# Setup of the general fallback pass moved from its own block into the flag-guarded branch of the main block

A Trainium2 kernel in raw Bass, reviewed for correctness before it was run.

## The reference

~~~python
import numpy as np
import jax
import jax.numpy as jnp
def _softmax(x, axis=-1):
    return jax.nn.softmax(x, axis=axis)
def _gelu(x):
    return jax.nn.gelu(x, approximate=True)
def _silu(x):
    return jax.nn.silu(x)
def _sigmoid(x):
    return jax.nn.sigmoid(x)
def _layernorm(x, axis=-1, eps=1e-05):
    m = jnp.mean(x, axis=axis, keepdims=True)
    v = jnp.var(x, axis=axis, keepdims=True)
    return (x - m) / jnp.sqrt(v + eps)
def _scatter_add(tgt, idx, src, axis=0):
    return tgt.at[idx].add(src)
def _segment_sum(src, seg, n):
    return jax.ops.segment_sum(src, seg, n)
kernel_name = 'mk_conv_preact_d2_conv_nchw256_r4_3fde74'
def setup_inputs(seed: int=0):
    np.random.seed(seed)
    _w = jnp.asarray
    def _rec_inputs():
        import jax
        import jax.numpy as jnp
        _gk = jax.random.key(seed)
        x = -0.0002091 + 1 * jax.random.normal(jax.random.fold_in(_gk, 1), (32, 64, 56, 56), jnp.float32)
        return x
    x = _rec_inputs()
    def _L0_conv_setup():
        import jax, jax.numpy as jnp
        import numpy as np
        from jax import lax
        EPS = 1e-05
        NEG_SLOPE = 0.01
        @jax.custom_vjp
        def bin_active(x):
            return jnp.sign(x)
        def _ba_fwd(x):
            return (jnp.sign(x), x)
        def _ba_bwd(x, g):
            scale = jnp.where((x >= 1.0) | (x <= -1.0), 0.01, 1.0)
            return (g * scale,)
        bin_active.defvjp(_ba_fwd, _ba_bwd)
        def channel_shuffle(x, groups=2):
            n, c, h, w = x.shape
            x = x.reshape(n, groups, c // groups, h, w)
            x = jnp.swapaxes(x, 1, 2)
            return x.reshape(n, c, h, w)
        def gconv3x3(x, w, stride=1, groups=2):
            return lax.conv_general_dilated(x, w, window_strides=(stride, stride), padding=((1, 1), (1, 1)), feature_group_count=groups, dimension_numbers=('NCHW', 'OIHW', 'NCHW'))
        def batchnorm_train(x, gamma, beta):
            mean = jnp.mean(x, axis=(0, 2, 3), keepdims=True)
            var = jnp.var(x, axis=(0, 2, 3), keepdims=True)
            xn = (x - mean) * lax.rsqrt(var + EPS)
            return xn * gamma[None, :, None, None] + beta[None, :, None, None]
        def leaky_relu(x):
            return jnp.where(x >= 0, x, NEG_SLOPE * x)
        key = jax.random.key(seed)
        ks = jax.random.split(key, 3)
        in_planes, planes = (64, 32)
        x = jax.random.normal(ks[0], (32, in_planes, 56, 56), dtype=jnp.float32)
        w1 = jax.random.normal(ks[1], (planes, in_planes // 2, 3, 3), dtype=jnp.float32) * 0.05
        w2 = jax.random.normal(ks[2], (planes, 2 * planes // 2, 3, 3), dtype=jnp.float32) * 0.05
        g1 = jnp.ones((planes,), jnp.float32)
        b1 = jnp.zeros((planes,), jnp.float32)
        g2 = jnp.ones((2 * planes,), jnp.float32)
        b2 = jnp.zeros((2 * planes,), jnp.float32)
        g3 = jnp.ones((planes,), jnp.float32)
        b3 = jnp.zeros((planes,), jnp.float32)
        return {'x': x, 'w1': w1, 'w2': w2, 'g1': g1, 'b1': b1, 'g2': g2, 'b2': b2, 'g3': g3, 'b3': b3}
    _L0_conv_all = _L0_conv_setup()
    _L0_conv_in = {k: v for k, v in _L0_conv_all.items() if k in ('w1', 'w2', 'g1', 'b1', 'g2', 'b2', 'g3', 'b3')}
    del _L0_conv_all
    def _L1_conv_setup():
        import jax, jax.numpy as jnp
        import numpy as np
        C = 64
        G = 8
        K = 9
        DWK = 3
        OFFSET_SCALE = 1.0
        N, H, W = (8, 16, 16)
        key = jax.random.key(seed)
        ks = jax.random.split(key, 6)
        def init(k, shape, fan):
            return jax.random.normal(k, shape, jnp.float32) * fan ** (-0.5)
        return {'x': jax.random.normal(ks[0], (N, C, H, W), jnp.float32), 'dw_w': init(ks[1], (C, 1, DWK, DWK), DWK * DWK), 'dw_b': jnp.zeros((C,), jnp.float32), 'om_w': init(ks[2], (G * K * 3, C), C) * 0.01, 'om_b': jnp.zeros((G * K * 3,), jnp.float32), 'vp_w': init(ks[3], (C, C), C), 'vp_b': jnp.zeros((C,), jnp.float32), 'op_w': init(ks[4], (C, C), C)}
    _L1_conv_all = _L1_conv_setup()
    _L1_conv_in = {k: v for k, v in _L1_conv_all.items() if k in ('dw_w', 'dw_b', 'om_w', 'om_b', 'vp_w', 'vp_b', 'op_w')}
    del _L1_conv_all
    return {'x': x, 'L0_conv_w1': _L0_conv_in['w1'], 'L0_conv_w2': _L0_conv_in['w2'], 'L0_conv_g1': _L0_conv_in['g1'], 'L0_conv_b1': _L0_conv_in['b1'], 'L0_conv_g2': _L0_conv_in['g2'], 'L0_conv_b2': _L0_conv_in['b2'], 'L0_conv_g3': _L0_conv_in['g3'], 'L0_conv_b3': _L0_conv_in['b3'], 'L1_conv_dw_w': _L1_conv_in['dw_w'], 'L1_conv_dw_b': _L1_conv_in['dw_b'], 'L1_conv_om_w': _L1_conv_in['om_w'], 'L1_conv_om_b': _L1_conv_in['om_b'], 'L1_conv_vp_w': _L1_conv_in['vp_w'], 'L1_conv_vp_b': _L1_conv_in['vp_b'], 'L1_conv_op_w': _L1_conv_in['op_w']}
def reference(x, L0_conv_w1, L0_conv_w2, L0_conv_g1, L0_conv_b1, L0_conv_g2, L0_conv_b2, L0_conv_g3, L0_conv_b3, L1_conv_dw_w, L1_conv_dw_b, L1_conv_om_w, L1_conv_om_b, L1_conv_vp_w, L1_conv_vp_b, L1_conv_op_w):
    import jax
    import jax.numpy as jnp
    def _L0_conv_ref(x, w1, w2, g1, b1, g2, b2, g3, b3):
        import jax, jax.numpy as jnp
        import numpy as np
        from jax import lax
        EPS = 1e-05
        NEG_SLOPE = 0.01
        @jax.custom_vjp
        def bin_active(x):
            return jnp.sign(x)
        def _ba_fwd(x):
            return (jnp.sign(x), x)
        def _ba_bwd(x, g):
            scale = jnp.where((x >= 1.0) | (x <= -1.0), 0.01, 1.0)
            return (g * scale,)
        bin_active.defvjp(_ba_fwd, _ba_bwd)
        def channel_shuffle(x, groups=2):
            n, c, h, w = x.shape
            x = x.reshape(n, groups, c // groups, h, w)
            x = jnp.swapaxes(x, 1, 2)
            return x.reshape(n, c, h, w)
        def gconv3x3(x, w, stride=1, groups=2):
            return lax.conv_general_dilated(x, w, window_strides=(stride, stride), padding=((1, 1), (1, 1)), feature_group_count=groups, dimension_numbers=('NCHW', 'OIHW', 'NCHW'))
        def batchnorm_train(x, gamma, beta):
            mean = jnp.mean(x, axis=(0, 2, 3), keepdims=True)
            var = jnp.var(x, axis=(0, 2, 3), keepdims=True)
            xn = (x - mean) * lax.rsqrt(var + EPS)
            return xn * gamma[None, :, None, None] + beta[None, :, None, None]
        def leaky_relu(x):
            return jnp.where(x >= 0, x, NEG_SLOPE * x)
        x = channel_shuffle(x, 2)
        xa, xb = jnp.split(x, 2, axis=1)
        x1 = bin_active(x)
        x1 = gconv3x3(x1, w1, stride=1, groups=2)
        x1 = leaky_relu(x1)
        x2 = batchnorm_train(x1, g1, b1)
        x3 = jnp.concatenate((x2 + xa, xb), axis=1)
        x3 = batchnorm_train(x3, g2, b2)
        x3 = channel_shuffle(x3, 2)
        x4 = bin_active(x3)
        x4 = gconv3x3(x4, w2, stride=1, groups=2)
        x4 = leaky_relu(x4)
        x4 = batchnorm_train(x4, g3, b3)
        x5a, x5b = jnp.split(x3, 2, axis=1)
        return jnp.concatenate((x4 + x5a, x5b), axis=1)
    def _L1_conv_ref(x, dw_w, dw_b, om_w, om_b, vp_w, vp_b, op_w):
        import jax, jax.numpy as jnp
        import numpy as np
        C = 64
        G = 8
        K = 9
        DWK = 3
        OFFSET_SCALE = 1.0
        N, H, W = (8, 16, 16)
        n, c, h, w = x.shape
        cg = c // G
        L = h * w
        xf = x.transpose(0, 2, 3, 1).reshape(n, L, c)
        value = (xf @ vp_w.T + vp_b).reshape(n, L, G, cg)
        om_in = jax.lax.conv_general_dilated(x, dw_w, (1, 1), 'SAME', feature_group_count=c, dimension_numbers=('NCHW', 'OIHW', 'NCHW')) + dw_b[None, :, None, None]
        om = om_in.transpose(0, 2, 3, 1).reshape(n, L, c) @ om_w.T + om_b
        om = om.reshape(n, h, w, G, K * 3)
        off = om[..., :2 * K].reshape(n, h, w, G, K, 2) * OFFSET_SCALE
        mask = om[..., 2 * K:]
        d = jnp.arange(-1, 2, dtype=jnp.float32)
        dy, dx = jnp.meshgrid(d, d, indexing='ij')
        base = jnp.stack([dy.ravel(), dx.ravel()], -1)
        py = jnp.arange(h, dtype=jnp.float32).reshape(1, h, 1, 1, 1) + base[:, 0].reshape(1, 1, 1, 1, K) + off[..., 0]
        px = jnp.arange(w, dtype=jnp.float32).reshape(1, 1, w, 1, 1) + base[:, 1].reshape(1, 1, 1, 1, K) + off[..., 1]
        y0 = jnp.floor(py)
        x0 = jnp.floor(px)
        ty = py - y0
        tx = px - x0
        y0i = y0.astype(jnp.int32)
        x0i = x0.astype(jnp.int32)
        def gather(yi, xi, wgt):
            valid = (yi >= 0) & (yi < h) & (xi >= 0) & (xi < w)
            idx = jnp.clip(yi, 0, h - 1) * w + jnp.clip(xi, 0, w - 1)
            idx = idx.transpose(0, 1, 2, 4, 3).reshape(n, L * K, G)[..., None]
            g = jnp.take_along_axis(value, idx, axis=1)
            g = g.reshape(n, h, w, K, G, cg).transpose(0, 1, 2, 4, 3, 5)
            return g * (wgt * valid)[..., None]
        sampled = gather(y0i, x0i, (1 - ty) * (1 - tx)) + gather(y0i, x0i + 1, (1 - ty) * tx) + gather(y0i + 1, x0i, ty * (1 - tx)) + gather(y0i + 1, x0i + 1, ty * tx)
        out = jnp.einsum('nhwgk,nhwgkc->nhwgc', mask, sampled)
        out = out.reshape(n, L, c) @ op_w.T
        return out.reshape(n, h, w, c).transpose(0, 3, 1, 2)
    def _gn(v, G=32, eps=1e-05):
        B_, C_, H_, W_ = v.shape
        g = v.reshape(B_, G, C_ // G, H_, W_)
        m = jnp.mean(g, axis=(2, 3, 4), keepdims=True)
        s = jnp.var(g, axis=(2, 3, 4), keepdims=True)
        return ((g - m) / jnp.sqrt(s + eps)).reshape(v.shape)
    def _ln_c(v, eps=1e-06):
        m = jnp.mean(v, axis=1, keepdims=True)
        s = jnp.var(v, axis=1, keepdims=True)
        return (v - m) / jnp.sqrt(s + eps)
    def _ln_t(v, eps=1e-05):
        m = jnp.mean(v, axis=-1, keepdims=True)
        s = jnp.var(v, axis=-1, keepdims=True)
        return (v - m) / jnp.sqrt(s + eps)
    def _to_tokens(v):
        B_, C_, H_, W_ = v.shape
        return v.reshape(B_, C_, H_ * W_).transpose(0, 2, 1)
    def _from_tokens(t, like):
        B_, C_, H_, W_ = like.shape
        return t.transpose(0, 2, 1).reshape(B_, C_, H_, W_)
    x = x + _L0_conv_ref(_gn(x), L0_conv_w1, L0_conv_w2, L0_conv_g1, L0_conv_b1, L0_conv_g2, L0_conv_b2, L0_conv_g3, L0_conv_b3)
    x = x + _L1_conv_ref(_gn(x), L1_conv_dw_w, L1_conv_dw_b, L1_conv_om_w, L1_conv_om_b, L1_conv_vp_w, L1_conv_vp_b, L1_conv_op_w)
    return x
_drawn_inputs = setup_inputs
def setup_inputs(seed=0):
    import zlib
    import numpy as np
    out = dict(_drawn_inputs(seed))
    spreads = {'L0_conv_g1': (1.0, 0.2),
     'L0_conv_b1': (0.0, 0.8),
     'L0_conv_g2': (1.0, 0.2),
     'L0_conv_b2': (0.0, 0.1),
     'L0_conv_g3': (1.0, 0.2),
     'L0_conv_b3': (0.0, 0.1),
     'L1_conv_dw_b': (0.0, 0.8),
     'L1_conv_om_b': (0.0, 0.1),
     'L1_conv_vp_b': (0.0, 0.637)}
    factors = {'L1_conv_dw_w': 3.491, 'L1_conv_om_w': 3.482}
    for name, (base, spread) in spreads.items():
        noise = np.random.default_rng([zlib.crc32(name.encode()), seed]).standard_normal(out[name].shape)
        drawn = base * np.exp(spread * noise) if base else spread * noise
        out[name] = jnp.asarray(drawn.astype(out[name].dtype))
    for name, factor in factors.items():
        out[name] = (out[name] * factor).astype(out[name].dtype)
    return out
~~~

## The kernel before

This version passed the check below.

Parts that the change does not touch are left out, as marked.

~~~python
from contextlib import ExitStack
import numpy as np
import concourse.bass as bass
from concourse import mybir
f32 = mybir.dt.float32
i32 = mybir.dt.int32
bf16 = mybir.dt.bfloat16
ALU = mybir.AluOpType
ACT = mybir.ActivationFunctionType
AX = mybir.AxisListType
H = W = 56
HW = H * W
C = 64
CO = 32
S = 2
HH = H // 2
HALF = HH * W
TAPS = 9
PARTS = 3
CR = 7
NCH = HH // CR
CN = CR * W
PW = W + 2
NXB = 3
EPS = 1e-5
SLOPE = 0.01
BN_F = 6
G = 8
GK = G * TAPS
OMC = 3 * GK
LANES = 128
BR = 4
NT = H // BR
TN = BR * W
PIECES = 4
PIECE = HW // PIECES
BN3 = 448
BNP = PIECE // 2
BANK = 512
XL = 64
GS = 4
CT = 5
RT = 5
BAND = CT * BR * RT * 2
PC = BR * RT * 2
LINE = GS * 12 * PC + PC
SEEN = 12 * PC
QB = 36
QC = 64
VSLOT = 7
TP = 2 * W
TILES = HW // TP
VP = W + 5
# ... lines 54 to 58 left out
def l0_passes(nc, x, w1t, w2t, par, con, l1_d, l2_d, x3_d, ab3, pairs):
    ctx = ExitStack()
    with ctx:
        def sb(name, shape, dt=f32):
            return ctx.enter_context(nc.sbuf_tensor(name, shape, dt))
        def sem(name):
            return ctx.enter_context(nc.semaphore(name))
# ... lines 66 to 92 left out
        cv = [ctx.enter_context(nc.psum_tensor(f"cv{c}", [128, 512], f32)) for c in range(NCH)]
        ps = ctx.enter_context(nc.psum_tensor("ps", [128, 512], f32))
        NX = 4 * 16
        NS = 4 * 16
# ... lines 97 to 137 left out
        with nc.Block() as block:
# ... lines 139 to 157 left out
            def _(pool):
# ... lines 159 to 164 left out
                pool.wait_ge(cleared, 1)
            @block.vector
            def _(dve):
                then = steps(dve, w_split)
# ... lines 169 to 181 left out
        conv_ok, evac_ok, leaky_ok, cross_ok, used_ok = map(sem, ("conv_ok", "evac_ok", "leaky_ok", "cross_ok", "used_ok"))
        with nc.Block() as block:
            @block.sync
            def _(sp):
                def signs(p, u):
# ... lines 187 to 210 left out
                for u in range(2):
                    sp.wait_ge(l1_out[u], 16 * (pairs // 2))
            @block.vector
            def _(dve):
                def channel_stats(p, i, u):
# ... lines 216 to 271 left out
            def _(pool):
                def rstd(p, u):
                    pool.wait_ge(var_ok, p + 1)
                    pool.tensor_tensor(gs[:, u, 2, :], gs[:, u, 1, :], eps[:, :], ALU.add).then_inc(eps_ok, 1)
                    pool.wait_ge(eps_ok, p + 1)
                    pool.tensor_tensor(gs[:, u, 2, :], gs[:, u, 2, :], half[:, :], ALU.pow).then_inc(rstd_ok, 1)
# ... lines 278 to 324 left out
        ML, EL, MA, EA, ELA, MB, EB = range(7)
        AV = 8
        V1, COV, V2A, V2B, R1, R2A, R2B, SCA, SCB, A1, T0, T1, KA, KB, ALPHA = range(16, 31)
        with nc.Block() as block:
            @block.vector
            def _(dve):
                then = steps(dve, fold)
# ... lines 332 to 394 left out
            def _(pool):
                def rstd(out, var):
                    pool.tensor_scalar(sc[:, out:out + 1], sc[:, var:var + 1], EPS, None, ALU.add).then_inc(beps_ok, 1)
                    n[0] += 1
                    pool.wait_ge(beps_ok, n[0])
# ... lines 400 to 413 left out
        NL = 2 * 16
        with nc.Block() as block:
            @block.sync
            def _(sp):
                def load_l1(p, u):
# ... lines 419 to 457 left out
                for u in range(2):
                    sp.wait_ge(x3_out[u], NX * (pairs // 2))
                    sp.wait_ge(l2_out[u], NL * (pairs // 2))
            @block.vector
            def _(dve):
                def x3a(p, i, u):
# ... lines 464 to 533 left out
        M3, E3, V3, R3, A3, K3 = range(6)
        with nc.Block() as block:
            @block.vector
            def _(dve):
                then = steps(dve, fold3)
# ... lines 539 to 560 left out
            def _(pool):
                pool.wait_ge(var3_ok, 1)
                pool.tensor_scalar(sc[:, R3:R3 + 1], sc[:, V3:V3 + 1], EPS, None, ALU.add).then_inc(eps3_ok, 1)
                pool.wait_ge(eps3_ok, 1)
                pool.tensor_tensor(sc[:, R3:R3 + 1], sc[:, R3:R3 + 1], half[:, 0:1], ALU.pow).then_inc(rstd3_ok, 1)
def l1_pass(nc, x, x3_d, l2_d, ab3, flag, con3, wts3, omb, vpb, w_d, v_d, out, pairs):
    ctx = ExitStack()
    with ctx:
        def sb(name, shape, dt=f32):
            return ctx.enter_context(nc.sbuf_tensor(name, shape, dt))
        def sem(name):
            return ctx.enter_context(nc.semaphore(name))
        def pm(name, cols):
            return ctx.enter_context(nc.psum_tensor(name, [128, cols], f32))
        N = NT * pairs
        cst = sb("cst", [128, 2, 128])
        wts = sb("wts", [128, W3])
        ombt = sb("ombt", [LANES, OMC])
        vbt = sb("vbt", [LANES, 2, C])
        smat = sb("smat", [128, CT, 128])
        y = sb("y", [128, 2, HW])
        x3h = sb("x3h", [128, 2, PIECE])
        l2h = sb("l2h", [128, 2, PIECE])
        xp = sb("xp", [128, PW * PW + 8])
        omin = sb("omin", [128, 2, BR, XL])
        dwt = sb("dwt", [128, 2, TAPS, TN])
# ... lines 587 to 598 left out
        g3 = sb("g3", [128, 4])
        eps = sb("eps3", [128, 2])
        spare = sb("spare3", [128, 1])
        minus1 = sb("minus1", [LANES, 1])
# ... lines 603 to 608 left out
        mh = mh_p[:, 0:3 * TAPS * BR * G].rearrange("p (a w z) -> p a w z", a=3, w=TAPS)
        image = xp[:, 0:PW * PW].rearrange("p (r w) -> p r w", w=PW)
        omw = wts[:, 0:OMC]
        vpw = wts[:, OMC:OMC + C]
        dww = wts[:, OMC + 3 * C:OMC + 3 * C + TAPS]
        dwb = wts[:, OMC + 3 * C + TAPS:W3]
        con_in, cleared3, band_clear, shifts, lines_in = map(sem, ("con3_in", "cleared3", "band_clear", "shifts", "lines_in"))
        with nc.Block() as block:
            @block.sync
            def _(sp):
                sp.dma_start(cst[:, :, :], con3).then_inc(con_in, 16)
                sp.dma_start(wts[:, :], wts3).then_inc(con_in, 16)
                sp.dma_start(ombt[:, :], omb).then_inc(con_in, 16)
                for k in range(2):
                    sp.dma_start(vbt[:, k, :], vpb).then_inc(con_in, 16)
                sp.wait_ge(band_clear, 1)
                for u in range(2):
                    sp.dma_start(w_d[u, :].rearrange("(l z) -> l z", z=LINE), abuf[:, u, 0, 0:LINE]).then_inc(lines_in, 16)
                sp.wait_ge(con_in, 5 * 16)
                sp.wait_ge(lines_in, 2 * 16)
            @block.vector
            def _(dve):
                dve.memset(abuf[:, :, :, :], 0.0).then_inc(band_clear, 1)
                dve.memset(smat[:, :, :], 0.0).then_inc(shifts, 1)
                dve.wait_ge(con_in, 5 * 16)
                dve.wait_ge(shifts, 1)
                for e in range(CT):
                    c = 2 - e
                    lo, hi = max(0, c), min(W, W + c)
                    for s in range(S):
                        ins = dve.tensor_copy(smat[:, e, XL * s + lo:XL * s + hi], cst[:, 1, XL * s + lo - c:XL * s + hi - c])
                ins.then_inc(shifts, 1)
                dve.wait_ge(shifts, 2)
            @block.gpsimd
            def _(pool):
                pool.memset(xp[:, :], 0.0)
                pool.memset(omin[:, :, :, :], 0.0)
                pool.memset(vbd[:, :, :, :, :, :, :], 0.0)
                pool.memset(l2h[:, :, :], 0.0)
                pool.memset(eps[:, 0:1], EPS)
                pool.memset(eps[:, 1:2], -0.5)
                pool.memset(minus1[:, :], -1.0)
                pool.memset(far[:, :], 0.0).then_inc(cleared3, 1)
# ... lines 652 to 664 left out
        vb_in = [sem(f"vb_in{u}") for u in range(VSLOT)]
        out_ok = [sem(f"out_ok{k}") for k in range(PIECES)]
        ENDS = [(PIECE * (k + 1) - 1) // TN for k in range(PIECES)]
        LOAD_AT = {2: (1, 2), 4: (1, 3), 9: (2, 0), 12: (2, 1)}
        HALVES = 2 * PIECES
        STATS_AT, GROUPS_AT = 7, 8
        NORM_ROWS = H // 4
        STORE_AT = {6: (0, 0), 9: (0, 1), 13: (0, 2), 2: (1, 3)}
# ... lines 673 to 680 left out
        def phase(i, j):
            return NT * i + j + 5
        with nc.Block() as block:
            @block.sync
            def _(sp):
                def load_piece(q, k):
                    at = slice(PIECE * k, PIECE * (k + 1))
                    wait(sp, y_ok, 2 * (PIECES * q + k - 1))
                    sp.sem_inc(passed)
                    wait(sp, out_ok[k], 16 * (q - 1))
                    sp.sem_inc(passed)
                    sp.dma_start(y[:, bass.ts(q % 2, 1), at].rearrange("p a f -> p (a f)"),
# ... lines 693 to 698 left out
                def store_piece(q, k):
# ... lines 700 to 702 left out
                    sp.dma_start(out.rearrange("(q s) c f -> q (s c) f", s=S)[bass.ts(q, 1), :, at].rearrange("a p f -> (a p) f"),
                                 y[:, bass.ts(q % 2, 1), at].rearrange("p a f -> p (a f)")).then_inc(out_ok[k], 16)
                def read_weights(i, j):
                    u = j % 2
# ... lines 707 to 721 left out
                def read_values(i, j):
# ... lines 723 to 727 left out
                    for g in range(GS):
                        src = bass.AP(rows.tensor, rows.offset + BR * 2 * G * g, [[BR * C, 32], [32 * BR * C, 2 * S], [1, BR * 2 * G]])
                        to = vbd[g:g + 125:4, :, :, j % VSLOT, g, :, :].rearrange("p s b c z -> p (s b) (c z)")
                        sp.dma_start(to, src).then_inc(vb_in[j % VSLOT], 16)
                def step(i, j, first, last):
                    n = near(i, j, 2, first, last)
# ... lines 734 to 759 left out
                for k in range(PIECES):
                    sp.wait_ge(out_ok[k], 16 * pairs)
            @block.vector
            def _(dve):
                def sum_half(q, h):
# ... lines 765 to 773 left out
                    dve.wait_ge(y_ok, HALVES * q + h + 1)
                    dve.tensor_copy(spare[:, :], cst[:, 0, 0:1])
                    dve.bn_stats(bn3[:, h, :], yh).then_inc(bn3_ok, 1)
                def channel_stats(q):
# ... lines 778 to 785 left out
                def group_stats(q):
# ... lines 787 to 790 left out
                    dve.tensor_tensor(g3[:, 1:2], g3[:, 1:2], misc[:, 481:482], ALU.add).then_inc(vr3_ok, 1)
                    return dve.tensor_copy(spare[:, :], cst[:, 0, 0:1])
                def copy_values(i, j):
                    u = j % 2
                    wait(dve, v_out[u], 16 * turn(i, j))
                    for h in range(2):
                        at = TN + 2 * C * h
                        ins = dve.tensor_tensor(
                            vsb[:, u, :, :, 4 * h:4 * h + 4].rearrange("p g c a -> p a g c"),
                            misc[:, at:at + 2 * C].rearrange("p (a g c) -> p a g c", g=GS, c=G),
                            vbt[:, :, :].rearrange("p k (b g c) -> p (k b) g c", g=GS, c=G), ALU.add)
                    return ins
                def copy_om(i, j):
                    dve.wait_ge(om_ready, NT * i + j + 1)
                    dve.tensor_tensor(
                        oms[:, j % 2, :, :].rearrange("q w (k g) -> q w k g", g=G),
                        om_p[:, :].rearrange("q (k z) -> q k z", k=BR)[:, :, 0:OMC].rearrange("q k (w g) -> q w k g", g=G),
                        ombt[:, :].rearrange("q (w g) -> q w g", g=G).unsqueeze(2).broadcast_to([LANES, 3 * TAPS, BR, G]),
                        ALU.add).then_inc(om_ok, 1)
                def mask_hats(i, j):
# ... lines 811 to 871 left out
            def _(pool):
                def deviation(q):
                    pool.wait_ge(vr3_ok, q + 1)
                    wait(pool, xp_ok, 4 * q)
                    pool.tensor_tensor(g3[:, 2:3], g3[:, 1:2], eps[:, 0:1], ALU.add).then_inc(ep3_ok, 1)
                    pool.wait_ge(ep3_ok, q + 1)
                    pool.tensor_tensor(g3[:, 2:3], g3[:, 2:3], eps[:, 1:2], ALU.pow).then_inc(rs3_ok, 1)
                    pool.wait_ge(rs3_ok, q + 1)
                    pool.tensor_tensor(g3[:, 3:4], g3[:, 0:1], g3[:, 2:3], ALU.mult).then_inc(nb3_ok, 1)
# ... lines 881 to 999 left out
            def _(pe):
                def groups(q):
                    pe.wait_ge(rh3_ok, q + 1)
                    return pe.matmul(misc[:, 480:482], cst[:, 0, :], rh3[:, :], start=True, stop=True)
                def value_row(i, j, k, s):
                    at = (BR * j + k + 1) * PW + 1
                    to = TN + C * k
                    return pe.matmul(misc[64 - 64 * s:128 - 64 * s, to:to + C], xp[64 * s:64 * s + 64, at:at + XL],
                                     vpw[64 * s:64 * s + 64, :], start=True, stop=True)
                def offset_row(i, j, k, s):
# ... lines 1010 to 1012 left out
                def project(i, j):
                    pe.wait_ge(accs_ok, NT * i + j + 1)
                    pe.sem_inc(carried)
                    for h, s in ((0, 0), (1, 1), (1, 0), (0, 1)):
                        mm = pe.matmul(misc[64 * s:64 * s + 64, TN // 2 * h:TN // 2 * (h + 1)],
                                       wts[64 * s:64 * s + 64, OMC + C * (1 + s):OMC + C * (2 + s)],
                                       accs[64 * s:64 * s + 64, j % 2, TN // 2 * h:TN // 2 * (h + 1)], start=True, stop=True)
                    return mm
# ... lines 1021 to 1056 left out
                def windows(i, j):
# ... lines 1058 to 1060 left out
                    for e in range(CT):
                        terms = [(a, b) for a in range(3) for b in range(3) if 2 - (a + b - 2) == e]
                        to = BANK * (e // 3) + 160 * (e % 3)
                        for n, (a, b) in enumerate(terms):
                            mm = pe.matmul(win_p[:, to:to + 160], smat[:, e, :],
                                           pr[:, j % 2, 0:RT, a, b, :].rearrange("p r (k g) -> p k r g", g=G),
                                           start=n == 0, stop=n == len(terms) - 1)
# ... lines 1068 to 1109 left out
def flag_far(nc, far, flag, total_p):
    with ExitStack() as ctx:
        total = ctx.enter_context(nc.sbuf_tensor("far_total", [LANES, 2], f32))
        summed, joined, flagged = (ctx.enter_context(nc.semaphore(n)) for n in ("far_summed", "far_joined", "far_flagged"))
        with nc.Block() as block:
            @block.vector
            def _(dve):
                dve.memset(total[:, 1:2], 1.0)
# ... lines 1118 to 1125 left out
def general_pass(nc, x, x3_d, l2_d, ab3, flag, con3, wts3, omb, vpb, places, vpad, out, samples):
    with ExitStack() as ctx:
        def sb(name, shape, dt=f32):
            return ctx.enter_context(nc.sbuf_tensor(name, shape, dt))
        def sem(name):
            return ctx.enter_context(nc.semaphore(name))
        cst = sb("g_cst", [128, 2, 128])
        wts = sb("g_wts", [128, W3])
        ombt = sb("g_omb", [TP, OMC])
        vbt = sb("g_vpb", [TP, C])
        plc = sb("g_places", [TP, 3, GK])
        zero = sb("g_zero", [VP, VP * C // G])
        y = sb("g_y", [C, HW])
        x3s = sb("g_x3", [C, HW])
        l2s = sb("g_l2", [C, HW])
        xp = sb("g_xp", [C, PW, PW])
        omin = sb("g_omin", [C, HW])
        bn = sb("g_bn", [C, HW // BN3, BN_F])
        mv = sb("g_mv", [C, 2])
        rh = sb("g_rh", [C, 2])
        gst = sb("g_gst", [C, 4])
        eps = sb("g_eps", [C, 2])
        spare = sb("g_spare", [C, 1])
        stage = sb("g_stage", [C, 2, TP])
# ... lines 1150 to 1159 left out
        wt = sb("g_wt", [TP, 4, GK])
        place = sb("g_place", [TP, 4, GK])
        idx = sb("g_idx", [TP, 4, GK], i32)
        got = sb("g_got", [TP, 4, GK, C // G])
        acc = sb("g_acc", [TP, C])
        acct = sb("g_acct", [C, TP])
        ps = [ctx.enter_context(nc.psum_tensor(f"g_ps{k}", [128, BANK], f32)) for k in range(4)]
        st_p, v_p, om_p, o_p = ps
        omw = wts[0:C, 0:OMC]
        vpw = wts[0:C, OMC:OMC + C]
        opw = wts[0:C, OMC + C:OMC + 3 * C]
        dww = wts[0:C, OMC + 3 * C:OMC + 3 * C + TAPS]
        dwb = wts[0:C, OMC + 3 * C + TAPS:W3]
        con_in, zeroed, ready, padded = map(sem, ("g_con_in", "g_zeroed", "g_ready", "g_padded"))
        in_ok, x1_ok, bn_ok, rh_ok, st_ok, var_ok, dev_ok, out_ok = map(sem, (
            "g_in", "g_x1", "g_bn", "g_rh", "g_st", "g_var", "g_dev", "g_out"))
        pool_ok, pre_ok, tile_ok, carrier = map(sem, ("g_pool", "g_pre", "g_tile", "g_carrier"))
        vst_ok, v_ready, vs_ok, v_in = map(sem, ("g_vst", "g_v_ready", "g_vs_ok", "g_v_in"))
        ost_ok, om_ready, idx_ok, got_in, got_ok, acc_ok, t_ready, t_ok, o_ready, y_ok = map(sem, (
            "g_ost", "g_om_ready", "g_idx", "g_got_in", "g_got_ok", "g_acc_ok", "g_t_ready", "g_t_ok", "g_o_ready", "g_y"))
        def chain(eng, done, start):
            n = [0]
            def then(ins):
                n[0] += 1
                ins.then_inc(done, 1)
                eng.wait_ge(done, start + n[0])
            return then, n
        with nc.Block() as block:
            @block.sync
            def _(sp):
                for to, fr in ((cst[:, :, :], con3), (wts[:, :], wts3), (ombt[:, :], omb[0:TP, :]),
                               (vbt[:, :], vpb[0:TP, :])):
                    sp.dma_start(to, fr).then_inc(con_in, 16)
                sp.dma_start(plc[:, :, :], places).then_inc(out_ok, 16)
                sp.wait_ge(zeroed, 1)
                for g in range(G):
                    sp.dma_start(vpad[g * VP * VP:(g + 1) * VP * VP, :].rearrange("(r w) c -> r (w c)", r=VP),
                                 zero[:, :]).then_inc(padded, 16)
                sp.wait_ge(con_in, 4 * 16)
                sp.wait_ge(out_ok, 16)
                sp.wait_ge(padded, G * 16)
            @block.vector
            def _(dve):
                dve.memset(zero[:, :], 0.0).then_inc(zeroed, 1)
                dve.memset(l2s[:, :], 0.0)
                dve.memset(xp[:, :, :], 0.0)
                dve.memset(eps[:, 0:1], EPS)
                dve.memset(eps[:, 1:2], -0.5).then_inc(ready, 1)
                dve.wait_ge(ready, 1)
        PRE = 2 + 4 + 3 + TAPS
        TILE = 15
        with nc.Block() as block:
            @block.sync
            def _(sp):
                far = sp.value_load(flag[0:1, 0:1], min_val=0, max_val=1)
                with sp.If(far > 0):
                    with sp.Fori(0, samples) as n:
                        one = bass.ts(n, 1)
                        sp.wait_ge(con_in, 4 * 16)
                        sp.wait_ge(out_ok, 16 * n + 16)
                        sp.dma_start(y[:, :], x[one, :, :].rearrange("a c f -> (a c) f")).then_inc(in_ok, 16)
                        sp.dma_start(x3s[:, :], x3_d[one, :, :].rearrange("a c f -> (a c) f")).then_inc(in_ok, 16)
                        sp.dma_start(l2s[0:CO, :], l2_d[one, :, :].rearrange("a c f -> (a c) f")).then_inc(in_ok, 16)
                        with sp.Fori(0, TILES) as t:
                            sp.wait_ge(vs_ok, TILES * n + t + 1)
                            for r in range(2):
                                sp.dma_start(
                                    vpad.rearrange("(g r w) c -> r w g c", g=G, r=VP)[bass.ds(2 * t + r + 2, 1), 2:2 + W, :, :].rearrange("a w g c -> (a w) g c"),
                                    vs[W * r:W * (r + 1), :].rearrange("p (g c) -> p g c", g=G)).then_inc(v_in, 16)
                        sp.wait_ge(y_ok, TILES * (n + 1))
                        sp.dma_start(out[one, :, :].rearrange("a c f -> (a c) f"), y[:, :]).then_inc(out_ok, 16)
                    sp.wait_ge(out_ok, 16 * samples + 16)
                sp.wait_ge(con_in, 4 * 16)
            @block.vector
            def _(dve):
                def x1_and_norm(n):
                    then, used = chain(dve, pre_ok, PRE * n)
                    dve.wait_ge(in_ok, 48 * (n + 1))
                    then(dve.scalar_tensor_tensor(out=y[:, :], in0=y[:, :], scalar=ab3[0:C, 1:2], in1=x3s[:, :],
                                                  op0=ALU.add, op1=ALU.add))
                    then(dve.scalar_tensor_tensor(out=y[:, :], in0=l2s[:, :], scalar=ab3[0:C, 0:1], in1=y[:, :],
                                                  op0=ALU.mult, op1=ALU.add))
                    for c in range(HW // BN3):
                        b = dve.bn_stats(bn[:, c, :], y[:, BN3 * c:BN3 * (c + 1)])
                    then(b)
                    dve.tensor_copy(spare[:, :], bn[:, 0, 0:1])
                    then(dve.bn_aggr(mv[:, :], bn[:, :, :].rearrange("p c f -> p (c f)")))
                    dve.tensor_copy(rh[:, 0:1], mv[:, 0:1])
                    then(dve.tensor_tensor(rh[:, 1:2], mv[:, 0:1], mv[:, 0:1], ALU.mult))
                    dve.tensor_tensor(rh[:, 1:2], rh[:, 1:2], mv[:, 1:2], ALU.add).then_inc(rh_ok, 1)
                    dve.wait_ge(st_ok, n + 1)
                    then(dve.tensor_scalar(gst[:, 0:1], st_p[0:C, 0:1], -1.0, None, ALU.mult))
                    then(dve.tensor_tensor(gst[:, 1:2], st_p[0:C, 0:1], gst[:, 0:1], ALU.mult))
                    dve.tensor_tensor(gst[:, 1:2], gst[:, 1:2], st_p[0:C, 1:2], ALU.add).then_inc(var_ok, 1)
                    dve.wait_ge(dev_ok, n + 1)
                    image = y[:, :].rearrange("p (r w) -> p r w", w=W)
                    then(dve.tensor_scalar(xp[:, 1:1 + H, 1:1 + W], image, gst[:, 2:3], gst[:, 3:4], ALU.mult, ALU.add))
                    conv = omin[:, :].rearrange("p (r w) -> p r w", w=W)
                    then(dve.tensor_scalar(conv, xp[:, 0:H, 0:W], dww[:, 0:1], dwb, ALU.mult, ALU.add))
                    for k in range(1, TAPS):
                        then(dve.scalar_tensor_tensor(out=conv, in0=xp[:, k // 3:k // 3 + H, k % 3:k % 3 + W],
                                                      scalar=dww[:, k:k + 1], in1=conv, op0=ALU.mult, op1=ALU.add))
                    then(dve.tensor_copy(base[:, :, :], plc[:, 0:2, :]))
                    dve.tensor_copy(spare[:, :], eps[:, 0:1])
                    assert used[0] == PRE, used
                def values(T, t):
                    dve.tensor_scalar(stage[:, 0, :].rearrange("p (r w) -> p r w", w=W), xp[:, bass.ds(2 * t + 1, 2), 1:1 + W],
                                      1.0, None, ALU.mult).then_inc(vst_ok, 1)
                    dve.wait_ge(v_ready, T + 1)
                    dve.tensor_tensor(vs[:, :], v_p[0:TP, 0:C], vbt[:, :], ALU.add).then_inc(vs_ok, 1)
                    dve.wait_ge(v_in, 32 * T + 32)
                    dve.tensor_copy(spare[:, :], eps[:, 0:1])
                def tile(T, t):
                    then, used = chain(dve, tile_ok, TILE * T)
# ... lines 1274 to 1276 left out
                    dve.wait_ge(om_ready, T + 1)
                    then(tt(oms[:, :], om_p[0:TP, 0:OMC], ombt[:, :], ALU.add))
                    then(tt(pos[:, :, :], base[:, :, :], oms[:, 0:2 * GK].rearrange("p (a k) -> p a k", a=2), ALU.add))
                    then(ts(pos[:, :, :], pos[:, :, :], -2.0, float(H + 1), ALU.max, ALU.min))
# ... lines 1281 to 1286 left out
                    ts(rest[:, :, :], frac[:, :, :], -1.0, 1.0, ALU.mult, ALU.add)
                    then(ts(low[:, :, :], low[:, :, :], -2.0, float(H + 1), ALU.max, ALU.min))
                    tt(mk[:, 0, :], oms[:, 2 * GK:OMC], rest[:, 0, :], ALU.mult)
                    tt(mk[:, 1, :], oms[:, 2 * GK:OMC], frac[:, 0, :], ALU.mult)
                    then(ts(place[:, 0, :], low[:, 0, :], float(VP), None, ALU.mult))
                    for a in range(2):
                        tt(wt[:, 2 * a, :], mk[:, a, :], rest[:, 1, :], ALU.mult)
                        tt(wt[:, 2 * a + 1, :], mk[:, a, :], frac[:, 1, :], ALU.mult)
                    then(tt(place[:, 0, :], place[:, 0, :], low[:, 1, :], ALU.add))
                    then(tt(place[:, 0, :], place[:, 0, :], plc[:, 2, :], ALU.add))
                    for c, at in ((1, 1), (2, VP), (3, VP + 1)):
                        ins = ts(place[:, c, :], place[:, 0, :], float(at), None, ALU.add)
                    then(ins)
                    dve.tensor_copy(idx[:, :, :], place[:, :, :]).then_inc(idx_ok, 1)
                    dve.wait_ge(got_ok, T + 1)
                    then(tt(got[:, :, :, :], got[:, :, :, :], wt[:, :, :].unsqueeze(3).broadcast_to([TP, 4, GK, C // G]), ALU.mult))
                    dve.tensor_reduce(acc[:, :], got[:, :, :, :].rearrange("p a (k g) c -> p (g c) (a k)", g=G), AX.X,
                                      ALU.add).then_inc(acc_ok, 1)
                    dve.wait_ge(t_ready, T + 1)
                    dve.tensor_copy(acct[:, :], o_p[0:C, 0:TP]).then_inc(t_ok, 1)
                    dve.wait_ge(o_ready, T + 1)
                    yt = y[:, :].rearrange("p (a f) -> p a f", f=TP)[:, bass.ts(t, 1), :]
                    then(tt(yt, yt, st_p[0:C, 0:TP].rearrange("p (a f) -> p a f", a=1), ALU.add))
                    dve.tensor_copy(spare[:, :], y[:, 0:1]).then_inc(y_ok, 1)
                    assert used[0] == TILE, used
                far = dve.value_load(flag[0:1, 0:1], min_val=0, max_val=1)
                with dve.If(far > 0):
                    with dve.Fori(0, samples) as n:
                        x1_and_norm(n)
                        with dve.Fori(0, TILES) as t:
                            values(TILES * n + t, t)
                        with dve.Fori(0, TILES) as t:
                            tile(TILES * n + t, t)
                dve.wait_ge(ready, 1)
            @block.gpsimd
            def _(pool):
                far = pool.value_load(flag[0:1, 0:1], min_val=0, max_val=1)
                with pool.If(far > 0):
                    with pool.Fori(0, samples) as n:
                        then, used = chain(pool, pool_ok, 2 * n)
                        pool.wait_ge(var_ok, n + 1)
                        then(pool.tensor_tensor(gst[:, 2:3], gst[:, 1:2], eps[:, 0:1], ALU.add))
                        then(pool.tensor_tensor(gst[:, 2:3], gst[:, 2:3], eps[:, 1:2], ALU.pow))
                        pool.tensor_tensor(gst[:, 3:4], gst[:, 0:1], gst[:, 2:3], ALU.mult).then_inc(dev_ok, 1)
                        pool.wait_ge(v_in, 32 * TILES * (n + 1))
                        pool.sem_inc(carrier)
                        with pool.Fori(0, TILES) as t:
                            pool.wait_ge(idx_ok, TILES * n + t + 1)
                            pool.sem_inc(carrier)
                            for k in range(GK):
                                for c in range(4):
                                    pool.indirect_dma_start(out=got[:, c, k, :], out_offset=None, in_=vpad,
                                                            in_offset=bass.IndirectOffsetOnAxis(ap=idx[:, c, k:k + 1], axis=0)).then_inc(got_in, 16)
                            pool.wait_ge(got_in, 16 * 4 * GK)
                            pool.sem_inc(got_ok)
                            pool.inc_swdge_sem([got_in], [16 * 4 * GK], mode="sub")
                pool.wait_ge(ready, 1)
            @block.tensor
            def _(pe):
                far = pe.value_load(flag[0:1, 0:1], min_val=0, max_val=1)
                with pe.If(far > 0):
                    with pe.Fori(0, samples) as n:
                        pe.wait_ge(rh_ok, n + 1)
                        pe.matmul(st_p[:, 0:2], cst[0:C, 0, :], rh[:, :], start=True, stop=True).then_inc(st_ok, 1)
                        with pe.Fori(0, TILES) as t:
                            pe.wait_ge(vst_ok, TILES * n + t + 1)
                            pe.matmul(v_p[0:TP, 0:C], stage[:, 0, :], vpw, start=True, stop=True).then_inc(v_ready, 1)
                        with pe.Fori(0, TILES) as t:
                            T = TILES * n + t
                            pe.wait_ge(ost_ok, T + 1)
                            pe.matmul(om_p[0:TP, 0:OMC], stage[:, 1, :], omw, start=True, stop=True).then_inc(om_ready, 1)
                            pe.wait_ge(acc_ok, T + 1)
                            pe.matmul(o_p[0:C, 0:TP], acc[:, :], cst[0:TP, 1, 0:TP], start=True, stop=True).then_inc(t_ready, 1)
                            pe.wait_ge(t_ok, T + 1)
                            pe.matmul(st_p[:, 0:TP], opw, acct[:, :], start=True, stop=True).then_inc(o_ready, 1)
                pe.wait_ge(ready, 1)
def program(nc, x, w1t, w2t, par, con, con3, wts3, omb, vpb, places, out):
    samples = x.shape[0]
    pairs = samples // S
    l1_d = nc.dram_tensor("l1_scratch", [pairs, 128, HALF], f32).ap()
    l2_d = nc.dram_tensor("l2_scratch", [pairs, S * CO, HW], f32).ap()
    x3_d = nc.dram_tensor("x3_scratch", [samples, C, HW], f32).ap()
    w_d = nc.dram_tensor("weight_scratch", [2, LANES * LINE], f32).ap()
    v_d = nc.dram_tensor("rows_scratch", [2, LANES * BR * C], f32).ap()
    vpad = nc.dram_tensor("value_scratch", [G * VP * VP, C // G], f32).ap()
    with nc.sbuf_tensor("ab3", [128, 2], f32) as ab3, nc.sbuf_tensor("flag", [1, 1], i32) as flag:
        l0_passes(nc, x, w1t, w2t, par, con, l1_d, l2_d, x3_d, ab3, pairs)
        l1_pass(nc, x, x3_d, l2_d, ab3, flag, con3, wts3, omb, vpb, w_d, v_d, out, pairs)
        l2_s = l2_d.rearrange("q (s c) f -> (q s) c f", s=S)
        general_pass(nc, x, x3_d, l2_s, ab3, flag, con3, wts3, omb, vpb, places, vpad, out, samples)
def kernel(x, L0_conv_w1, L0_conv_w2, L0_conv_g1, L0_conv_b1, L0_conv_g2, L0_conv_b2, L0_conv_g3, L0_conv_b3,
           L1_conv_dw_w, L1_conv_dw_b, L1_conv_om_w, L1_conv_om_b, L1_conv_vp_w, L1_conv_vp_b, L1_conv_op_w):
    import concourse.bacc as bacc
    from concourse.bass_utils import run_bass_kernel_spmd
    samples = x.shape[0]
    at = np.arange(128)
    par = np.zeros((128, 8), np.float32)
    for col, v in ((G1, L0_conv_g1), (B1, L0_conv_b1), (G2A, L0_conv_g2[:CO]), (G2B, L0_conv_g2[CO:]),
                   (B2A, L0_conv_b2[:CO]), (B2B, L0_conv_b2[CO:]), (G3, L0_conv_g3), (B3, L0_conv_b3)):
        par[:, col] = v[at % CO]
    h, s, o = at // 64, at // CO % S, at % CO
    con = np.zeros((128, 3, 128), np.float32)
    con[:, 0] = 0.25 * ((s[:, None] == s) & (o[:, None] // 4 == o // 4) & (o[:, None] % 2 == o % 2))
# ... lines 1390 to 1396 left out
    om_b = np.concatenate([yx_b, om_b[:, 2 * TAPS:].T.reshape(GK)])
    wts3 = np.zeros((128, W3), np.float32)
    for s in range(S):
        r = slice(C * s, C * (s + 1))
        wts3[r, 0:OMC] = om.T
        wts3[r, OMC:OMC + C] = L1_conv_vp_w.T
        wts3[r, OMC + C * (1 + s):OMC + C * (2 + s)] = L1_conv_op_w.T
        wts3[r, OMC + 3 * C:OMC + 3 * C + TAPS] = L1_conv_dw_w.reshape(C, TAPS)
        wts3[r, W3 - 1] = L1_conv_dw_b
    con3 = np.zeros((128, 2, 128), np.float32)
    con3[:, 0, :] = 0.5 * (at[:, None] // 2 == at[None, :] // 2)
    con3[:, 1, :] = np.eye(128)
    lane, tap, group = np.arange(TP)[:, None], np.arange(GK) // G, np.arange(GK) % G
    places = np.zeros((TP, 3, GK), np.float32)
    places[:, 0] = lane // W + tap // 3 - 1
    places[:, 1] = lane % W + tap % 3 - 1
    places[:, 2] = group * VP * VP + 2 * VP + 2
    arrays = dict(
        x=x.reshape(samples, C, HW),
        w1t=L0_conv_w1.transpose(1, 2, 3, 0).reshape(CO, TAPS, CO),
        w2t=L0_conv_w2.transpose(1, 2, 3, 0).reshape(CO // 2, 2, TAPS, CO).transpose(1, 0, 2, 3),
        par=par, con=con, con3=con3, wts3=wts3,
        omb=np.tile(om_b[None], (LANES, 1)), vpb=np.tile(L1_conv_vp_b[None], (LANES, 1)), places=places)
    nc = bacc.Bacc("TRN2", target_bir_lowering=False, num_devices=1)
    args = []
    for name in arrays:
        arrays[name] = np.ascontiguousarray(arrays[name])
        args.append(nc.dram_tensor(name, arrays[name].shape, mybir.dt.from_np(arrays[name].dtype), kind="ExternalInput").ap())
    out = nc.dram_tensor("out", (samples, C, HW), f32, kind="ExternalOutput").ap()
# ... lines 1426 to 1429 left out
~~~

## The change

The general deformable-sampling pass is only needed when some offset leaves the range the fast pass handles, which `flag` reports. Its setup (constant loads, zero fills and the zeroing of the padded value scratch in DRAM) ran on every call in a separate block. The change puts that setup inside each engine's `If(far > 0)`, so the usual call skips the DMAs, the memsets and one block boundary. The barrier that separated setup from use is replaced by the existing semaphores plus an SP wait on `ready`.

~~~diff
--- before.py
+++ after.py
@@ -1183,40 +1183,29 @@
                 n[0] += 1
                 ins.then_inc(done, 1)
                 eng.wait_ge(done, start + n[0])
             return then, n
-        with nc.Block() as block:
-            @block.sync
-            def _(sp):
-                for to, fr in ((cst[:, :, :], con3), (wts[:, :], wts3), (ombt[:, :], omb[0:TP, :]),
-                               (vbt[:, :], vpb[0:TP, :])):
-                    sp.dma_start(to, fr).then_inc(con_in, 16)
-                sp.dma_start(plc[:, :, :], places).then_inc(out_ok, 16)
-                sp.wait_ge(zeroed, 1)
-                for g in range(G):
-                    sp.dma_start(vpad[g * VP * VP:(g + 1) * VP * VP, :].rearrange("(r w) c -> r (w c)", r=VP),
-                                 zero[:, :]).then_inc(padded, 16)
-                sp.wait_ge(con_in, 4 * 16)
-                sp.wait_ge(out_ok, 16)
-                sp.wait_ge(padded, G * 16)
-            @block.vector
-            def _(dve):
-                dve.memset(zero[:, :], 0.0).then_inc(zeroed, 1)
-                dve.memset(l2s[:, :], 0.0)
-                dve.memset(xp[:, :, :], 0.0)
-                dve.memset(eps[:, 0:1], EPS)
-                dve.memset(eps[:, 1:2], -0.5).then_inc(ready, 1)
-                dve.wait_ge(ready, 1)
         PRE = 2 + 4 + 3 + TAPS
         TILE = 15
         with nc.Block() as block:
             @block.sync
             def _(sp):
                 far = sp.value_load(flag[0:1, 0:1], min_val=0, max_val=1)
                 with sp.If(far > 0):
+                    for to, fr in ((cst[:, :, :], con3), (wts[:, :], wts3), (ombt[:, :], omb[0:TP, :]),
+                                   (vbt[:, :], vpb[0:TP, :])):
+                        sp.dma_start(to, fr).then_inc(con_in, 16)
+                    sp.dma_start(plc[:, :, :], places).then_inc(out_ok, 16)
+                    sp.wait_ge(zeroed, 1)
+                    for g in range(G):
+                        sp.dma_start(vpad[g * VP * VP:(g + 1) * VP * VP, :].rearrange("(r w) c -> r (w c)", r=VP),
+                                     zero[:, :]).then_inc(padded, 16)
+                    sp.wait_ge(con_in, 4 * 16)
+                    sp.wait_ge(out_ok, 16)
+                    sp.wait_ge(padded, G * 16)
                     with sp.Fori(0, samples) as n:
                         one = bass.ts(n, 1)
-                        sp.wait_ge(con_in, 4 * 16)
+                        sp.wait_ge(ready, 1)
                         sp.wait_ge(out_ok, 16 * n + 16)
                         sp.dma_start(y[:, :], x[one, :, :].rearrange("a c f -> (a c) f")).then_inc(in_ok, 16)
                         sp.dma_start(x3s[:, :], x3_d[one, :, :].rearrange("a c f -> (a c) f")).then_inc(in_ok, 16)
                         sp.dma_start(l2s[0:CO, :], l2_d[one, :, :].rearrange("a c f -> (a c) f")).then_inc(in_ok, 16)
@@ -1228,9 +1217,8 @@
                                     vs[W * r:W * (r + 1), :].rearrange("p (g c) -> p g c", g=G)).then_inc(v_in, 16)
                         sp.wait_ge(y_ok, TILES * (n + 1))
                         sp.dma_start(out[one, :, :].rearrange("a c f -> (a c) f"), y[:, :]).then_inc(out_ok, 16)
                     sp.wait_ge(out_ok, 16 * samples + 16)
-                sp.wait_ge(con_in, 4 * 16)
             @block.vector
             def _(dve):
                 def x1_and_norm(n):
                     then, used = chain(dve, pre_ok, PRE * n)
@@ -1310,15 +1298,20 @@
                     dve.tensor_copy(spare[:, :], y[:, 0:1]).then_inc(y_ok, 1)
                     assert used[0] == TILE, used
                 far = dve.value_load(flag[0:1, 0:1], min_val=0, max_val=1)
                 with dve.If(far > 0):
+                    dve.memset(zero[:, :], 0.0).then_inc(zeroed, 1)
+                    dve.memset(l2s[:, :], 0.0)
+                    dve.memset(xp[:, :, :], 0.0)
+                    dve.memset(eps[:, 0:1], EPS)
+                    dve.memset(eps[:, 1:2], -0.5).then_inc(ready, 1)
+                    dve.wait_ge(ready, 1)
                     with dve.Fori(0, samples) as n:
                         x1_and_norm(n)
                         with dve.Fori(0, TILES) as t:
                             values(TILES * n + t, t)
                         with dve.Fori(0, TILES) as t:
                             tile(TILES * n + t, t)
-                dve.wait_ge(ready, 1)
             @block.gpsimd
             def _(pool):
                 far = pool.value_load(flag[0:1, 0:1], min_val=0, max_val=1)
                 with pool.If(far > 0):
@@ -1339,9 +1332,8 @@
                                                             in_offset=bass.IndirectOffsetOnAxis(ap=idx[:, c, k:k + 1], axis=0)).then_inc(got_in, 16)
                             pool.wait_ge(got_in, 16 * 4 * GK)
                             pool.sem_inc(got_ok)
                             pool.inc_swdge_sem([got_in], [16 * 4 * GK], mode="sub")
-                pool.wait_ge(ready, 1)
             @block.tensor
             def _(pe):
                 far = pe.value_load(flag[0:1, 0:1], min_val=0, max_val=1)
                 with pe.If(far > 0):
@@ -1358,9 +1350,8 @@
                             pe.wait_ge(acc_ok, T + 1)
                             pe.matmul(o_p[0:C, 0:TP], acc[:, :], cst[0:TP, 1, 0:TP], start=True, stop=True).then_inc(t_ready, 1)
                             pe.wait_ge(t_ok, T + 1)
                             pe.matmul(st_p[:, 0:TP], opw, acct[:, :], start=True, stop=True).then_inc(o_ready, 1)
-                pe.wait_ge(ready, 1)
 def program(nc, x, w1t, w2t, par, con, con3, wts3, omb, vpb, places, out):
     samples = x.shape[0]
     pairs = samples // S
     l1_d = nc.dram_tensor("l1_scratch", [pairs, 128, HALF], f32).ap()
~~~

## The check

The check is the build for the chip, then a run in the instruction-level simulator with its race detector on. The run must end, and the outputs must be finite and agree with the reference within bounds. The ways it can end:

A. it passes
B. a data race: two accesses to the same memory (SBUF, PSUM or DRAM) that nothing orders, a PSUM bank conflict among them
C. a semaphore race: a wait that different increments can meet, or an increment or clear that is not ordered with a wait and can change what the wait sees
D. deadlock or hang: instructions wait on each other for ever, whether the build finds the cycle, the simulator stops, or the run times out
E. NaN or inf turns up in an output or on the way
F. wrong values: finite, but they differ from the reference by more than the check allows
G. a read of memory that was never written or still holds another tile's data, or an access out of bounds
H. the build refuses the kernel: no space, an operand or instruction that the hardware rules do not allow, or a check of the builder such as low-precision accumulation
I. the chip stops the program with an error

## The review, before the run

The main risk is that a block boundary has gone. Everything it ordered must now follow from semaphores inside the branch, and nothing outside the branch may still wait on something that happens only inside it.

**Waits outside the branch.** When `far` is 0, `con_in` and `ready` are never raised. Four trailing waits followed the `If`: `sp.wait_ge(con_in, 4 * 16)` and one `wait_ge(ready, 1)` each on vector, gpsimd and tensor. All four are removed. Had one stayed, the skipped path would hang. None did.

**`flag`.** `value_load(flag[0:1, 0:1])` now comes directly after the previous pass's last block, with no setup block between. `flag_far` has its own `flagged` semaphore and block. Other phase changes in this file also rely on one block boundary. The end of `flag_far` is not shown, so this rests on that pattern.

**Start of the taken branch.** DVE clears `zero` and raises `zeroed`. SP waits for it before the eight stores into `vpad`. DVE waits for nothing from SP until `in_ok`, so there is no cycle.

**Counts.**
- `con_in` gets 4 × 16 and the wait is 64.
- `padded` gets 8 × 16 and the wait is `G * 16` = 128.
- `out_ok` gets 16 from `places` and 16 per sample. The waits are 16, then `16 * n + 16`, then `16 * samples + 16`, as before.
- `in_ok` gets 48 per sample.
- `ready` goes to 1 once and every wait on it asks for 1.

**`l2s`.** DVE clears all 64 rows and SP later loads `l2s[0:CO, :]`. The new `sp.wait_ge(ready, 1)` comes before that DMA. `ready` is raised by the last memset of the same in-order engine, so it covers the `l2s` memset too. Without this wait there would be a write-write race.

**`cst`, `wts`, `ombt`, `vbt`, `plc`.** SP waits for all of these loads before issuing the sample loads that raise `in_ok`. DVE waits on `in_ok` before reading `dww`, `dwb` and `plc`. PE's first matmul waits on `rh_ok`, which DVE raises after `in_ok`. The chain is transitive and closed.

**`xp` and `eps`.** DVE waits on its own `ready` before the sample loop. Pool reads `eps` only after `var_ok`, which DVE raises after that wait.

**`vpad`.** The zero stores finish at `padded` before SP enters the sample loop, so the later value stores cannot cross them. Pool gathers after `v_in`, which only those later stores raise.

**SBUF reuse.** The general tensors may share addresses with the earlier pass. That pass drains its output DMAs with `sp.wait_ge(out_ok[k], 16 * pairs)`, and its last block ends before any new write. The old setup wrote after the same point.

**Which path runs.** The fast pass covers offsets of about ±1 (`CT = 5`, three hats per axis). The drawn weights give an offset spread near 0.12 plus a bias spread near 0.1. An estimated maximum over all positions is about 0.85 to 0.95, so `far` is very likely 0. The moved code is then built but not run, and `out` comes from the fast pass unchanged. If `far` were 1, the arithmetic is unchanged and the chains above hold.

**Numerics and shapes.** No operand, slice or dtype changed.

**Least trusted place.** Each engine body now ends directly at its `If`, with no instruction after it. The old trailing waits had no data purpose, so they may have kept the block after the branch from being empty for the builder. A block's exit should emit its own branch or barrier there. The second doubt is `sp.wait_ge(ready, 1)` followed by a second wait before the DMA. Elsewhere the code puts a `sem_inc` after such waits. This matters only on the taken path.

Chances: A 86%, B 4%, C 1%, D 2%, E 0.5%, F 1%, G 1%, H 4%, I 0.5%.

Forecast: A.

## The result

The version passed the check. It also gave the right result on a Trainium2 chip.

## Which parts matter

Each of these was run through the same check:

- the change without its part at lines 1187 to 1208 (from `with nc.Block() as block:`) of the kernel before: passed the check
- the change without its part at lines 1216 to 1218 (from `with sp.Fori(0, samples) as n:`) of the kernel before: passed the check
- the change without its part at lines 1314 to 1314 (from `with dve.Fori(0, samples) as n:`) of the kernel before: passed the check

## Why

The runs with a part left out decide which path the check takes.

**The branch is not taken.**
- Without the part at lines 1216 to 1218, SP has no setup in its branch, while the old block is still deleted. No instruction then raises `con_in`, yet the sample loop still begins with `sp.wait_ge(con_in, 4 * 16)`. A taken branch would stop there on the first trip. That run passed.
- Without the part at line 1314, nothing raises `zeroed` or `ready`. A taken branch would stop SP at `sp.wait_ge(zeroed, 1)`. That run passed too.

So `far` is 0 on the check's inputs. All engines skip their bodies, and `out` is what `l1_pass` stored.

**What must hold on the skipped path.** No wait left outside the `If` may need an increment that moved inside it. Before the change, four waits followed the branches: `sp.wait_ge(con_in, 4 * 16)` on SP and `wait_ge(ready, 1)` on vector, gpsimd and tensor. The separate setup block met them on every call. The change moves the increments under `If(far > 0)` and deletes all four waits. Had one stayed, its engine would have waited for ever with `far` at 0. That slip was not run; it follows from the code.

**The flag read.** `value_load(flag[0:1, 0:1], ...)` now comes one block earlier after `flag_far`. This part is executed. It passed with the setup block deleted, and with the block kept (the run without lines 1187 to 1208). The lines at the end of `flag_far` are left out above, so the ordering there rests on those passes.

**The empty tails.** Each body now ends at its `If`. The build accepted that, and the run ended.

**The taken path, by reading only (not run).**
- `l2s`: DVE clears all rows and SP loads rows 0 to 31. `sp.wait_ge(ready, 1)` stands before that load, and `ready` is raised by the last memset, after the one of `l2s`. Without that wait, the clear and the load would write the same rows with nothing to order them.
- Constants: SP waits for `con_in` at 64 and `out_ok` at 16 before the loads that raise `in_ok`. DVE waits for `in_ok`, and PE waits for `rh_ok` after it.
- `vpad`: eight zero stores raise `padded` to 128, and `sp.wait_ge(padded, G * 16)` stands before the sample loop that stores values.
- `out_ok` still starts with the 16 of `places`, so `16 * n + 16` keeps its count.

**What the evidence does not settle.** No run through the check shown here executes the moved setup. The run that kept the old block would, on a taken path, have started the branch with `zeroed` and `ready` already at 1 and `out_ok` already at 16. Its pass says nothing about those waits. A fault inside the branch that the build accepts would not show in this check.

## On a chip

The Trainium2 run gave the right result, but the result does not say that its inputs raise `flag`, so the moved setup may never have run on the chip. What the waits on full DMA counts mean there rests on the Trainium skill's DMA page: a DMA's full increment of 16 means all its data has landed. Where several DMAs share a semaphore, as on `con_in` and `padded`, the wait asks for their whole sum. For the rest of the taken path nothing shown covers a chip run.

## The review in hindsight

The forecast was right. Two steps decided it: the search for waits left outside the branch ("All four are removed"), and the judgement that `far` is very likely 0, so that "The moved code is then built but not run".

The second step gave a maximum offset of 0.85 to 0.95 without showing the calculation. That is a thin margin to lean on, but the runs with parts left out now confirm the conclusion.

The second doubt, `sp.wait_ge(ready, 1)` "followed by a second wait before the DMA", stays open, because no run through the check takes that path. The form of the pair is not new: the earlier version had `sp.wait_ge(con_in, 4 * 16)` and then the `out_ok` wait at the same place. But SP had already met that `con_in` wait in the setup block, while the wait on `ready` now gives the order for `l2s`. The least trusted place, the bodies that end at the `If`, caused no trouble.

## What to carry to other kernels

When setup moves under a runtime condition, list every wait outside the condition and check that none needs an increment that moved inside; here four trailing waits had to go with the setup. Then find out which path the check takes. In this change, two versions that would hang on the taken path passed, so a pass here vouches for the build and for the run of the skipped path, not for the run of the guarded code; that needs an input that raises the flag. Where a block boundary goes, look for a semaphore to replace each ordering it gave, as `ready` does for `l2s`.
